# A change to a kernel

A Trainium2 kernel in raw Bass. Each change is traced through the code before it is run; then its result is given, and at the end why.

## The inputs

The reference program's inputs, by name, type and shape:

~~~text
L0_attn_a_X: float32 [8, 512, 128]
L0_attn_a_w_qkv: float32 [128, 3072]
L0_attn_a_w_kvkv: float32 [128, 4096]
L0_attn_a_w_out: float32 [1024, 128]
L0_attn_a_b_out: float32 [128]
L0_attn_b_Wq: float32 [6, 128, 128]
L0_attn_b_bq: float32 [6, 128]
L0_attn_b_Wk: float32 [6, 128, 128]
L0_attn_b_bk: float32 [6, 128]
L0_attn_b_Wv: float32 [6, 128, 128]
L0_attn_b_bv: float32 [6, 128]
L0_attn_b_Wo: float32 [6, 128, 128]
L0_attn_b_bo: float32 [6, 128]
L0_attn_b_omega: float32 [6, 8, 8]
L0_attn_b_g1: float32 [6, 128]
L0_attn_b_be1: float32 [6, 128]
L0_attn_b_W1: float32 [6, 128, 512]
L0_attn_b_bf1: float32 [6, 512]
L0_attn_b_W2: float32 [6, 512, 128]
L0_attn_b_bf2: float32 [6, 128]
L0_attn_b_g2: float32 [6, 128]
L0_attn_b_be2: float32 [6, 128]
L0_ffn_gate_w: float32 [16, 128]
L0_ffn_expert_bias: float32 [16]
L0_ffn_w_gate: float32 [16, 128, 128]
L0_ffn_w_up: float32 [16, 128, 128]
L0_ffn_w_down: float32 [16, 128, 128]
L0_ffn_shared_gate_w: float32 [128, 128]
L0_ffn_shared_up_w: float32 [128, 128]
L0_ffn_shared_down_w: float32 [128, 128]
~~~

## The kernel

This version passes the check below. Parts that the changes do not touch are left out, as marked.

~~~python
from contextlib import ExitStack
import concourse.bass as bass
import concourse.mybir as mybir
import numpy as np
F32 = mybir.dt.float32
BF16 = mybir.dt.bfloat16
F32R = mybir.dt.float32r
ALU = mybir.AluOpType
ACT = mybir.ActivationFunctionType
AX = mybir.AxisListType
P = 128
TILES = 4
SEQ = TILES * P
LN_EPS = 1e-5
STAGES = ("a", "ffn", "b", "ffn")
def norm_block(nc, mem, groups, attention, tag, loads=None):
    with ExitStack() as ctx:
        def sb(name, shape, dt=F32):
            return ctx.enter_context(nc.sbuf_tensor(tag + name, shape, dt))
# ... lines 20 to 106 left out
                            t = nc.tensor.transpose(ps_t[g % 2][:, c * P:(c + 1) * P], xn[g % 2][:, c, :], mem["ident"][:])
# ... lines 108 to 114 left out
    return sum(plan.FILLS[step].split().count(bank) for step in steps)
class Slot:
    def __init__(self, plan, steps, passed, slots, group, layer, parity, new_weights=False, build=None, final=False):
        self.plan = plan
# ... lines 119 to 125 left out
        self.parity = parity
        self.parity_in = (parity + self.shift) % 2
    def of(self, phase):
        return self.group + {"in": self.shift, "mix": 0, "out": -1}[phase]
    def fill(self, bank, step):
        plan = self.plan
        n = sum(fills(plan, p, bank) for p in self.passed) + fills(plan, self.steps[:self.steps.index(step)], bank)
        return self.slots * fills(plan, plan.SLOT, bank) + n
def pipeline(e, plan, weights_in, weights_out, body, order=None):
    def run(slot, sequence):
        for step in slot.steps if order is None else [step for step in order if plan.joins(step, slot.steps)]:
# ... lines 137 to 142 left out
    run(Slot(plan, plan.LEAD, [], 0, 0, 0, 0, new_weights=True), {"in": 0, "next": 1})
# ... lines 144 to 148 left out
        weights_out(l, slot(1, 1, final=final))
# ... lines 150 to 158 left out
    for l in range(plan.LAYERS):
        layer(l, l == plan.LAYERS - 1)
# ... lines 161 to 172 stand in the diff
    WITH = dict(rot="Ys", scale="inc")
    END = "T3 W3 inv outs".split()
    FIRST = [step for step in SLOT if step not in ("T3", "W3", "inv", "outs")]
    TAIL = [step for step in SLOT if step[0] in "STWio" and step not in ("St", "inc")]
    def joins(self, step, steps):
        return self.WITH.get(step, step) in steps
def attention_block(nc, mem, ins, B):
    H, HD, EPS = 16, 64, 1e-8
    PAIRS = H // 2
    U = 2 * TILES
    D_MAJOR = dict(q=0, k=1, kk=2, vk=4)
    TOKEN_MAJOR = slice(2 * P, 5 * P)
    plan = AttentionPlan()
    plan.B, plan.LAYERS = B, PAIRS
    with ExitStack() as ctx:
        def sb(name, shape, dt=F32):
            return ctx.enter_context(nc.sbuf_tensor("a_" + name, shape, dt))
# ... lines 190 to 193 left out
        w_o = sb("w_o", [P, P])
        x_hi, x_lo = sb("x_hi", [P, SEQ], F32R), sb("x_lo", [P, SEQ], F32R)
        qv = sb("qv", [P, TILES, 2, P])
        kkT = sb("kkT", [P, SEQ])
        k_own, k_swap = sb("k_own", [P, SEQ]), sb("k_swap", [P, SEQ])
        k_cos, k_sin = sb("k_cos", [P, SEQ]), sb("k_sin", [P, SEQ])
        y_own, y_swap = sb("y_own", [P, SEQ]), sb("y_swap", [P, SEQ])
        y_cos, y_sin = sb("y_cos", [P, SEQ]), sb("y_sin", [P, SEQ])
        state = sb("state", [P, TILES, 2, HD])
        lin = [sb(f"lin{h}", [P, TILES, 2, HD]) for h in range(2)]
        zk, zk_upto = sb("zk", [P, SEQ]), sb("zk_upto", [P, SEQ])
# ... lines 205 to 208 left out
        keys = [sb(f"keys{i}", [P, SEQ]) for i in range(2)]
        query = [sb(f"query{i}", [P, SEQ]) for i in range(2)]
        scale = [sb(f"scale{i}", [P, U]) for i in range(2)]
        neg_max = sb("neg_max", [P, U])
        shift = sb("shift", [P, U])
        row_sum = sb("row_sum", [P, U])
# ... lines 215 to 222 stand in the diff
        ps_s = ctx.enter_context(nc.psum_tensor("a_s", [P, 2, 512], F32))
        for n in range(2):
            ps[f"a{n}"], ps[f"s{n}"] = ps_a[:, n, :], ps_s[:, n, :]
        yz = ps_a[:].rearrange("p s (c a n) -> p s c a n", c=TILES, a=2)
        def by_half(tokens):
            return tokens[:].rearrange("p (c s n) -> p s c n", c=TILES, s=2)
# ... lines 229 to 236 stand in the diff
        def begin(e, names):
            for n in names.split():
                e.sem_inc(s[n], 1)
        def wait(e, name, slot, n):
            e.wait_ge(s[name], slot.of(PHASE[name]) * EVENTS[name] + (n + 1))
        def wait_filled(e, bank, slot, step):
            e.wait_ge(filled[bank], slot.fill(bank, step) + 2)
        def wait_emptied(e, bank, slot, step):
            e.wait_ge(emptied[bank], slot.fill(bank, step) + 2)
        def wait_free(e, bank, slot, step):
            e.wait_ge(emptied[bank], slot.fill(bank, step) + 1)
        def wait_staged(e, hp, slot, step=None):
# ... lines 249 to 253 left out
        def rows(h):
            return slice(h * HD, (h + 1) * HD)
        with nc.Block() as block:
            @block.sync
            def _(sp):
# ... lines 259 to 282 left out
                sp.wait_ge(w_loaded, PAIRS * 16)
                for n in ("k_swapped", "y_swapped"):
# ... lines 285 to 291 stand in the diff
                def weights_in(hp, slot):
                    pass
                def weights_out(hp, slot):
                    pass
                def body(step, slot, sequence):
                    if step in ("X", "Xn"):
                        ahead = 2 * (step == "Xn")
                        if ahead:
                            wait_filled(pool, "a1", slot, "P3")
                            pool.nop(nofuse=True)
                        x_ = sequence_of(mem["xT"], sequence["in" if step == "X" else "next"])
                        nc.gpsimd.tensor_copy(x_hi[:], x_).then_inc(s["xcopy"], 1)
# ... lines 304 to 314 stand in the diff
                        nc.gpsimd.tensor_tensor(k_sin[:], k_swap[:], mem["sin_swap"][:], ALU.mult).then_inc(s["k_sind"], 1)
                        wait(pool, "k_sind", slot, 1)
                        wait(pool, "k_cosd", slot, 1)
                        pool.nop(nofuse=True)
                        nc.gpsimd.tensor_tensor(keys[slot.parity_in][:], k_cos[:], k_sin[:], ALU.add).then_inc(s["keys"], 1)
# ... lines 320 to 326 left out
            def _(pe):
# ... lines 328 to 334 left out
                def body(step, slot, sequence):
                    def free(bank):
                        wait_free(pe, bank, slot, step)
                    def ready(bank, of):
                        wait_emptied(pe, bank, slot, of)
                    def project(bank, operands, n=512):
# ... lines 341 to 344 left out
                        t.then_inc(filled[bank], 1)
                    def project_rows(bank, name):
                        at = D_MAJOR[name] * P
                        project(bank, lambda w, x: (w[:, at:at + P], x[:]))
                    def project_tokens(bank, c):
                        project(bank, lambda w, x: (x[:, c * P:(c + 1) * P], w[:, TOKEN_MAJOR]), 3 * P)
                    tokens = tok[slot.parity_in]
                    if step == "P0":
                        if slot.new_weights:
                            pe.wait_ge(made_in, slot.layer + (2 + slot.shift))
                            pe.nop(nofuse=True)
                        wait(pe, "xcopy", slot, 2)
# ... lines 357 to 383 left out
                    elif step == "St":
# ... lines 385 to 391 left out
                                nc.tensor.matmul(ps["a2"][rows(h), c * HD:(c + 1) * HD],
                                                 tokens[:, c, 2 * P + h * HD:2 * P + (h + 1) * HD],
                                                 tokens[:, c, h * HD:(h + 1) * HD], start=True, stop=True)
                        for c in range(TILES):
                            at = (TILES - 1 + c) * HD
                            for h in range(2):
                                t = nc.tensor.matmul(ps["a2"][rows(h), at:at + HD],
                                                     tokens[rows(0), c, 2 * P + h * HD:2 * P + (h + 1) * HD],
                                                     tokens[rows(0), c, h * HD:(h + 1) * HD], start=True, stop=True)
                        t.then_inc(filled["a2"], 1)
                    elif step == "Yi":
# ... lines 403 to 426 stand in the diff
                        for c in range(TILES):
                            for r in range(4):
                                at = c * P + 32 * r
# ... lines 430 to 451 stand in the diff
                            pe.wait_ge(s["keys"], slot.of("mix") + 2)
                            pe.wait_ge(s["query"], slot.of("mix") + 2)
                        own = slice(c * P, (c + 1) * P)
# ... lines 455 to 462 stand in the diff
                                                     mem["ident16"][rows(h), half, :],
                                                     mem["future16"][rows(h), half, half * HD:P],
                                                     start=False, stop=half == 1)
                                if half:
# ... lines 467 to 484 stand in the diff
                            ready(bank, f"T{c}")
                        if c == 0:
                            free("z")
                        values = tok[slot.parity if c < TILES - 1 else 1 - slot.parity]
                        for j in range(c + 1):
                            for h in range(2):
                                t = nc.tensor.matmul(ps["z"][rows(h), c * P:(c + 1) * P],
# ... lines 492 to 494 left out
                                                     skip_group_check=True)
# ... lines 496 to 499 left out
            def _(act):
# ... lines 501 to 510 left out
                def body(step, slot, sequence):
                    def full(bank):
                        wait_filled(act, bank, slot, step)
# ... lines 514 to 518 left out
                    elif step in ("P1", "P2"):
# ... lines 520 to 522 left out
                        for n, bank in enumerate(plan.FILLS[step].split()):
                            full(bank)
                            nc.scalar.copy(tok[slot.parity_in][:, 2 * (step == "P2") + n, :],
                                           ps[bank][:, 0:3 * P]).then_inc(emptied[bank], 1)
                    elif step == "P3":
                        for dst, bank in ((k_own, "a0"), (kkT, "a1")):
                            full(bank)
                            nc.scalar.copy(dst[:], ps[bank]).then_inc(emptied[bank], 1)
                    elif step == "Ys":
                        full("a0")
# ... lines 533 to 549 stand in the diff
                        if c == 0:
                            act.wait_ge(s["inv"], slot.of("mix") + 1)
# ... lines 552 to 559 left out
            def _(dve):
# ... lines 561 to 572 left out
                def body(step, slot, sequence):
                    def full(bank):
                        wait_filled(dve, bank, slot, step)
# ... lines 576 to 586 left out
                    elif step == "St":
                        full("a2")
                        for c in range(TILES - 1):
                            if c:
                                wait(dve, "statec", slot, c)
                            nc.vector.tensor_tensor(state[:, c + 1, 0, :], ps["a2"][:, c * HD:(c + 1) * HD],
                                                    mem["state0"][:] if c == 0 else state[:, c, 0, :],
                                                    ALU.add).then_inc(s["statec"], 1)
                        wait(dve, "statec", slot, TILES - 1)
                        nc.vector.tensor_tensor(state[:, :, 1, :],
                                                ps["a2"][:, (TILES - 1) * HD:(2 * TILES - 1) * HD]
                                                .rearrange("p (c n) -> p c n", c=TILES),
                                                state[:, :, 0, :], ALU.add).then_inc(emptied["a2"], 1)
                    elif step == "Ys":
                        wait_emptied(dve, "a1", slot, "P3")
                        wait_emptied(dve, "a0", slot, "Ys")
                        nc.vector.tensor_tensor(by_half(zk), yz[:, :, :, 1, :], by_half(kkT),
                                                ALU.mult).then_inc(emptied["a1"], 1)
                        wait_emptied(dve, "a1", slot, "Ys")
                        nc.vector.tensor_tensor_scan(zk_upto[:], mem["ones"][:], zk[:], 0.0, ALU.mult,
                                                     ALU.add).then_inc(s["zk_sums"], 1)
                    elif step == "inc":
                        full("a2")
                        nc.vector.tensor_scalar(norm2[:], ps["a2"][:, 0:U], float(HD * HD), 0.0,
                                                ALU.add, ALU.max).then_inc(emptied["a2"], 1)
# ... lines 612 to 617 left out
                        nc.vector.tensor_tensor(query[slot.parity_in][:], y_cos[:], y_sin[:], ALU.add).then_inc(s["query"], 1)
# ... lines 619 to 626 left out
                    elif step[0] == "S":
# ... lines 628 to 631 left out
                        nc.vector.tensor_reduce(neg_max[:, two], ps_s[:, :, 0:(c + 1) * P], AX.X, ALU.max,
                                                negate=True).then_inc(s["negs"], 1)
                        wait(dve, "negs", slot, c + 1)
                        nc.vector.tensor_tensor(shift[:, two], neg_max[:, two], scale[slot.parity][:, two],
                                                ALU.mult).then_inc(s["shifts"], 1)
                    elif step == "W3":
# ... lines 638 to 651 stand in the diff
    LEAD = "turn project values mapq mapk keys sums S0 A0 S1".split()
    FIRST = "turn project values mapq A1 mapk keys weights sums S0 nums A0 S1".split()
# ... lines 654 to 656 left out
    DVE = "values Wo Wo_norm keys weights F1 sums S0 F2 nums F2_norm S1".split()
    WITH = dict(Wo_norm="Wo", F2_norm="F2", kz="mapk")
    FILLS = dict(weights="", turn="w0", project="w1 w0", values="n1", mapq="s0 s1", mapk="s2 s3", keys="w0 w1", sums="w0",
                 S0="s0 s1 s2 s3", S1="s0 s1 s2 s3", A0="n0", A1="n1",
                 nums="w0 n1", att="n0", Wo="n0", h1="n0", F1="s0 s1 n1 w1", F2="w1")
    def joins(self, step, steps):
        return self.WITH.get(step, step) in steps
    BANKS = ["w0", "w1", "s0", "s1", "s2", "s3", "n0", "n1"]
def transformer_block(nc, mem, ins, B):
    L, H, D, FEAT, FT = 6, 16, 8, 16, 4
    V = D + 1
    EPS = 1e-6 * FEAT
    PAIR = 2 * V
    SPAN, SPANS = P // 2, 2 * TILES
    PAD = 16
    ROOT = float(D) ** -0.25
    plan = TransformerPlan()
    plan.B, plan.LAYERS = B, L
    with ExitStack() as ctx:
        def sb(name, shape, dt=F32):
            return ctx.enter_context(nc.sbuf_tensor("t_" + name, shape, dt))
        def sem(name):
            return ctx.enter_context(nc.semaphore("t_" + name))
# ... lines 680 to 683 left out
        w_o = sb("w_o", [P, P])
# ... lines 685 to 688 left out
        rows = sb("rows", [P, 6, P])
# ... lines 690 to 697 left out
        phi_k = [sb(f"phi_k{t}", [P, SEQ]) for t in range(2)]
        kz = [sb(f"kz{t}", [P, SPANS, 2, SPAN]) for t in range(2)]
        k_tok = sb("k_tok", [P, 2, TILES, P])
        v_tok = sb("v_tok", [P, TILES, 2, H, V])
        v_pad = sb("v_pad", [P, SPANS, H // 2, 2, PAD])
        k_sum = sb("k_sum", [P, 2, SPANS - 1, PAIR])
        kv = sb("kv", [P, SPANS - 1, H, PAD])
# ... lines 705 to 712 stand in the diff
        m = {"stats": sb("stats", [P, TILES, 6]), "mean_var": sb("mean_var", [P, TILES, 2]),
             "var_eps": sb("var_eps", [P, TILES]), "rstd": sb("rstd", [P, TILES]), "xn": sb("xn", [P, TILES, P])}
# ... lines 715 to 718 left out
        own = [v_pad[SPAN * p:SPAN * (p + 1), :, :, p, :].rearrange("p (c s) k n -> p c s k n", s=2) for p in range(2)]
        ps = {k: ctx.enter_context(nc.psum_tensor("t_" + k, [P, 512], F32)) for k in plan.BANKS}
        filled = {k: sem("filled_" + k) for k in plan.BANKS}
        emptied = {k: sem("emptied_" + k) for k in plan.BANKS}
        EVENTS = dict(o_now=1, o_bias=1, phi_k=2, k_sums=3, kv=2, v_tok=1, v_pad=1, den=2, inv=2,
                      stats=8, mv=8, eps=2, rstd=2, xn=8, scaled=2, h1b=1, o_new=1)
        PHASE = {n: "in" if n in ("o_now", "phi_k", "k_sums", "kv", "v_tok", "v_pad") else "mix" if n in ("den", "inv") else "out"
# ... lines 726 to 736 left out
        with nc.Block() as block:
# ... lines 738 to 748 left out
            def begin(e, names):
                for n in names.split():
                    e.sem_inc(s[n], B + 1 if n == "o_new" else 1)
# ... lines 752 to 757 left out
            def wait(e, name, slot, n):
                e.wait_ge(s[name], slot.of(PHASE[name]) * EVENTS[name] + (n + 1 + (B if name == "o_new" else 0)))
            def wait_filled(e, bank, slot, step, n=0):
                e.wait_ge(filled[bank], slot.fill(bank, step) + (n + 2))
            def wait_emptied(e, bank, slot, step, n=0):
                e.wait_ge(emptied[bank], slot.fill(bank, step) + (n + 2))
            def wait_free(e, bank, slot, step, n=0):
                e.wait_ge(emptied[bank], slot.fill(bank, step) + (n + 1))
            def chunk(c):
                return slice(c * P, (c + 1) * P)
# ... lines 768 to 829 left out
            def _(pe):
                for k in plan.BANKS:
                    pe.sem_inc(filled[k], 1)
                def weights_in(l, slot):
                    pass
                def weights_out(l, slot):
# ... lines 836 to 841 stand in the diff
                    pe.nop(nofuse=True)
                    for u in range(SPANS):
# ... lines 844 to 871 left out
                def body(step, slot, sequence):
                    def free(bank, n=0):
                        wait_free(pe, bank, slot, step, n)
                    def ready(bank, of, n=0):
                        wait_emptied(pe, bank, slot, of, n)
# ... lines 877 to 880 left out
                            t = nc.tensor.transpose(ps["w0"][:, chunk(c)], o_now[:, c, :], mem["ident"][:])
# ... lines 882 to 895 left out
                            t = nc.tensor.matmul(ps["n1"][:, chunk(c)], oT[:, chunk(c)], w_in[:, 2, :],
                                                 start=True, stop=True)
                        t.then_inc(filled["n1"], 1)
                    elif step in ("mapq", "mapk"):
                        j = ("mapq", "mapk").index(step)
                        ready(("w1", "w0")[j], "project")
                        for t_, bank in enumerate((("s0", "s1"), ("s2", "s3"))[j]):
                            free(bank)
# ... lines 904 to 916 stand in the diff
                            ready(bank, "keys")
                        free("w0")
# ... lines 919 to 939 left out
                    elif step == "A1":
                        attend(slot, 1, slot.parity)
# ... lines 942 to 952 stand in the diff
                        free("n0")
                        for c in range(TILES):
                            t = nc.tensor.transpose(ps["n0"][:, chunk(c)], att[:, c, :], mem["ident"][:])
                        t.then_inc(filled["n0"], 1)
# ... lines 957 to 984 left out
                                t = nc.tensor.matmul(ps["w1"][:, chunk(c)], hid[f][:, chunk(c)], w_2[:, f, :],
                                                     start=f == 0, stop=f == FT - 1)
# ... lines 987 to 1013 left out
                    def full(bank):
                        wait_filled(act, bank, slot, step)
# ... lines 1016 to 1070 left out
            def _(dve):
# ... lines 1072 to 1128 left out
                def body(step, slot, sequence):
                    def full(bank):
                        wait_filled(dve, bank, slot, step)
                    if step == "values":
                        wait(dve, "v_pad", slot, 0)
                        full("n1")
                        for span, size in ((1, P), (0, SPAN)):
                            t = nc.vector.tensor_tensor(
                                v_tok[0:size, :, span, :, 0:D],
                                ps["n1"][0:size, :].rearrange("p (c h d) -> p c h d", c=TILES, h=H),
                                bv[0:size, :].rearrange("p (h d) -> p h d", h=H).unsqueeze(1)
# ... lines 1140 to 1149 stand in the diff
                        nc.vector.tensor_copy(k_sum[:, :, 0:2, :], new[:, :, 0:2, :]).then_inc(s["k_sums"], 1)
                        for c in range(1, TILES):
                            wait(dve, "k_sums", slot, c)
# ... lines 1153 to 1178 left out
                    elif step[0] == "S":
                        t_ = int(step[1])
                        for r in range(4):
                            full(f"s{r}")
                            nc.vector.tensor_tensor(mixed[t_][r][:],
                                                    ps[f"s{r}"][:].rearrange("p (u n) -> p u n", u=SPANS),
                                                    mem["upto"][:].unsqueeze(1).broadcast_to([P, SPANS, SPAN]),
                                                    ALU.mult).then_inc(emptied[f"s{r}"], 1)
                        if t_ == 1 and slot.of("in") + 2 < B:
                            second_part(slot.of("in") + 2)
# ... lines 1189 to 1205 stand in the diff
                        wait(dve, "o_bias", slot, 1)
                        full("n0")
                        nc.vector.tensor_tensor(res[:].rearrange("p c d -> p (c d)"), ps["n0"][:],
                                                o_bias[:].rearrange("p c d -> p (c d)"),
                                                ALU.add).then_inc(emptied["n0"], 1)
# ... lines 1211 to 1226 left out
                        nc.vector.tensor_tensor(res[:].rearrange("p c d -> p (c d)"), ps["w1"][:],
                                                h1b[:].rearrange("p c d -> p (c d)"),
                                                ALU.add).then_inc(emptied["w1"], 1)
# ... lines 1230 to 1245 left out
        def sb(name, shape, dt=F32):
            return ctx.enter_context(nc.sbuf_tensor(tag + name, shape, dt))
# ... lines 1248 to 1343 left out
                        t = nc.tensor.transpose(ps_t[:, c * P:(c + 1) * P], xn[:, c, :], mem["ident"][:])
# ... lines 1345 to 1363 left out
                        t = nc.tensor.transpose(ps_gate[0:E, c * P:(c + 1) * P], combine[:, c, :], mem["ident"][:])
# ... lines 1365 to 1423 left out
                def split(k):
                    w, hi, _, at = SPLITS[k]
                    nc.scalar.copy(hi[:, at], w[:, at]).then_inc(w_hi_done, 1)
# ... lines 1427 to 1508 left out
                def split(k):
                    w, hi, lo, at = SPLITS[k]
                    dve.wait_ge(w_hi_done, splits + k + 1)
                    nc.vector.tensor_tensor(lo[:, at], w[:, at], hi[:, at].bitcast(F32),
                                            ALU.subtract).then_inc(w_lo_done, 1)
# ... lines 1514 to 1635 left out
        mem = {}
# ... lines 1637 to 1693 left out
def lay_out(t):
# ... lines 1695 to 1701 left out
    f = "L0_attn_a_"
    HHD = t[f + "w_out"].shape[0]
# ... lines 1704 to 1709 stand in the diff
    a.update(tables(HD))
    f = "L0_attn_b_"
    L = t[f + "Wq"].shape[0]
# ... lines 1713 to 1715 left out
    heads, _, at = feature_places()
    omega = np.zeros((L, P // 2, 2 * P), np.float32)
    for col in range(2 * P):
        row = heads[col] % 8 * 8
        omega[:, row:row + 8, col] = t[f + "omega"][:, :, at[col]]
    a["t_omega"] = omega
    columns = [t[f + n][:, :, None] for n in ("bq", "bk", "g1", "be1")]
# ... lines 1723 to 1727 left out
    half, strip, head, sign, m = col // P, col // 32 % 4, col // 16 % 2, 1 - 2 * (col // 8 % 2), col % 8
# ... lines 1729 to 1738 left out
    ident, future = np.eye(P, dtype=f32), np.where(j > i, f32(-1e30), f32(0.0))
    bf16 = mybir.dt.np(BF16)
    key, query = i % (P // 2), j[:, :P // 2]
# ... lines 1742 to 1753 left out
        "ident16": np.tile(ident.reshape(2, HD, P).transpose(1, 0, 2), (2, 1, 1)).astype(bf16),
        "future16": np.tile(future.reshape(2, HD, P).transpose(1, 0, 2), (2, 1, 1)).astype(bf16),
# ... lines 1756 to 1768 left out
~~~

## The check

Each version is built for the chip and then run in the instruction-level simulator with its race detector on. The run must end, and the outputs must be finite and agree with the reference within bounds. A version can fail by a data race, a semaphore race, a deadlock, NaN or inf, wrong values, a read of memory that it has not written, or a refusal by the build. The simulator fills memory that was never written with NaN and refuses most reads of bytes that still belong to an earlier tile. The race detector takes semaphore waits and drains, with what follows from them, as order. Queue order serves between TensorE's matmuls and transposes, except in the row-tile case below; on another engine it does not order a compute instruction's write after an earlier compute instruction's read, whatever the distance. It also counts as data races, when nothing orders them, two engines on one PSUM bank and 32-partition quadrant, reads included; two matmuls from different row tiles of one tiling mode into one bank and quadrant; and two Pool instructions in which different Q7 cores both read or both write the same 16 partitions, the cores being counted from each operand's start partition. A wait on an engine's compute instruction covers its earlier compute instructions. Most reads of SBUF or PSUM bytes last written under another tensor's name are refused, padding included.

## Change 1, to the kernel above

~~~diff
--- before.py
+++ after.py
@@ -161,12 +161,12 @@
 def sequence_of(tokens, z):
     return tokens[:, z * SEQ:(z + 1) * SEQ] if isinstance(z, int) else tokens[:, bass.ds(z * SEQ, SEQ)]
 class AttentionPlan:
-    SLOT = ("P0 T3 S0 P1 W3 inv P2 S1 L outs T0 P3 weights T1 St Xn S2 W0 Yi W1 Ys T2 S3 W2 inc").split()
-    LEAD = "X P0 P1 P2 L P3 Xn St Yi Ys inc".split()
+    SLOT = ("P0 T3 S0 P1 W3 inv P2 S1 L outs T0 P3 weights T1 St Xn S2 W0 Yi Ya W1 Ys T2 S3 W2 inc").split()
+    LEAD = "X P0 P1 P2 L P3 Xn St Yi Ya Ys inc".split()
     ACT = "P0 T3 S0 P1 inv P2 S1 T0 P3 T1 S2 Ys T2 S3".split()
-    DVE = "W3 S0 inv S1 L outs P3 weights St S2 Ys S3 inc rot scale".split()
-    FILLS = dict(X="", Xn="", Yi="", P0="a0 a1", P1="a2 a0", P2="a1 a2", L="a0 a1", P3="a0 a1", St="a2",
-                 Ys="a0 a1", inc="a2", inv="t0", outs="a2", T0="t0", weights="", T1="t1", T2="t0 t1", T3="t0 t1",
+    DVE = "W3 S0 S1 L outs P3 weights St S2 Ys S3 inc rot scale".split()
+    FILLS = dict(X="", Xn="", Yi="", Ya="", P0="a0 a1", P1="a2 a0", P2="a1 a2", L="a0 a1", P3="a0 a1", St="a2",
+                 Ys="a0 a1", inc="a2", inv="", outs="a2 z", T0="t0 t1", weights="", T1="t0 t1", T2="t0 t1", T3="t0 t1",
                  **{f"S{c}": "s0 s1" for c in range(TILES)},
                  **{f"W{c}": "z" if c == TILES - 1 else "" for c in range(TILES)})
     BANKS = ["a0", "a1", "a2", "s0", "s1", "t0", "t1", "z"]
@@ -215,8 +215,6 @@
         inv_sum = sb("inv_sum", [P, U])
         prob = [[sb(f"prob{i}_{h}", [P, SEQ]) for h in range(2)] for i in range(2)]
         probT = [sb(f"probT{i}", [P, 2, SEQ]) for i in range(2)]
-        inv_wide = sb("inv_wide", [P, U, HD])
-        inv_rows = sb("inv_rows", [P, SEQ])
         headsT = sb("headsT", [P, SEQ])
         ps = {k: ctx.enter_context(nc.psum_tensor("a_" + k, [P, 512], F32)) for k in ("a2", "t0", "t1", "z")}
         ps_a = ctx.enter_context(nc.psum_tensor("a_a", [P, 2, 512], F32))
@@ -229,8 +227,8 @@
         filled = {k: sem("filled_" + k) for k in plan.BANKS}
         emptied = {k: sem("emptied_" + k) for k in plan.BANKS}
         EVENTS = dict(xcopy=2, k_swapped=32, k_cosd=1, k_sind=1, keys=1, y_swapped=32, y_parts=2, query=1, zk=1, zk_sums=1,
-                      statec=3, pows=1, n8=1, y_intra=1, scales=1, negs=4, shifts=4, inv=1, wide=1)
-        PHASE = {n: "mix" if n in ("negs", "shifts") else "out" if n in ("inv", "wide") else "in" for n in EVENTS}
+                      statec=3, pows=1, n8=1, y_intra=2, scales=1, negs=4, shifts=4, inv=1)
+        PHASE = {n: "mix" if n in ("negs", "shifts") else "out" if n == "inv" else "in" for n in EVENTS}
         s = {n: sem(n) for n in EVENTS}
         w_loaded, state_set = sem("w_loaded"), sem("state_set")
         made_in, made_out, w_built, wrapped = sem("made_in"), sem("made_out"), sem("w_built"), sem("wrapped")
@@ -285,7 +283,7 @@
                     sp.wait_ge(s[n], PAIRS * B * 32 + 1)
             @block.gpsimd
             def _(pool):
-                begin(pool, "xcopy k_sind keys pows wide")
+                begin(pool, "xcopy k_sind keys pows")
                 nc.gpsimd.tensor_copy(mem["xT"][:, B * SEQ:(B + 1) * SEQ], mem["xT"][:, 0:SEQ]).then_inc(wrapped, 1)
                 pool.wait_ge(wrapped, 1)
                 pool.nop(nofuse=True)
@@ -304,11 +302,6 @@
                         wait(pool, "xcopy", slot, ahead + 1)
                         pool.nop(nofuse=True)
                         nc.gpsimd.tensor_tensor(x_lo[:], x_, x_hi[:].bitcast(F32), ALU.subtract).then_inc(s["xcopy"], 1)
-                    elif step == "W3":
-                        wait(pool, "inv", slot, 1)
-                        pool.nop(nofuse=True)
-                        nc.gpsimd.tensor_copy(inv_wide[:], inv_sum[:].unsqueeze(2).broadcast_to([P, U, HD])
-                                              ).then_inc(s["wide"], 1)
                     elif step == "P3":
                         wait(pool, "k_swapped", slot, 32)
                         pool.nop(nofuse=True)
@@ -403,24 +396,31 @@
                         for half in range(2):
                             ready(f"a{half}", "P3")
                         for c in range(TILES):
-                            for half in range(2):
+                            for n in range(2):
+                                for half in range(2):
+                                    for h in range(2):
+                                        t = nc.tensor.matmul(yz[rows(h if n else 1 - h), half, c, n, :],
+                                                             tokens[rows(half), c, h * HD:(h + 1) * HD],
+                                                             lin[h][rows(half), c, n, :], start=c == 0 and n == 0, stop=False,
+                                                             skip_group_check=True)
+                        t.then_inc(s["y_intra"], 1)
+                    elif step in ("Ya", "Ys"):
+                        swapped = step == "Ys"
+                        if step == "Ya":
+                            ready("a2", "St")
+                        wait(pe, "y_intra", slot, 1 + swapped)
+                        pe.nop(nofuse=True)
+                        for c in range(TILES):
+                            for n in range(2):
+                                half = n ^ (not swapped)
                                 for h in range(2):
-                                    t = nc.tensor.matmul(yz[rows(h), half, c, :, :],
-                                                         tokens[rows(half), c, h * HD:(h + 1) * HD],
-                                                         lin[h][rows(half), c, :, :], start=c == 0, stop=False,
+                                    t = nc.tensor.matmul(yz[rows(h if n else 1 - h), half, c, n, :], state[rows(h), c, half, :],
+                                                         qv[rows(h), c, n, rows(half)], start=False, stop=False,
                                                          skip_group_check=True)
-                        t.then_inc(s["y_intra"], 1)
-                    elif step == "Ys":
-                        ready("a2", "St")
-                        wait(pe, "y_intra", slot, 1)
-                        pe.nop(nofuse=True)
-                        for half in range(2):
-                            for c in range(TILES):
-                                for h in range(2):
-                                    t = nc.tensor.matmul(yz[rows(h), half, c, :, :], state[rows(h), c, half, :],
-                                                         qv[rows(h), c, :, rows(half)], start=False, stop=c == TILES - 1,
-                                                         skip_group_check=True)
-                            t.then_inc(filled[f"a{half}"], 1)
+                                if swapped and c == TILES - 1:
+                                    t.then_inc(filled[f"a{half}"], 1)
+                        if not swapped:
+                            t.then_inc(s["y_intra"], 1)
                     elif step == "inc":
                         wait(pe, "zk_sums", slot, 1)
                         free("a2")
@@ -430,22 +430,17 @@
                                 t = nc.tensor.matmul(ps["a2"][32 * r:32 * (r + 1), 2 * c:2 * c + 2],
                                                      zk_upto[:, at:at + 32], mem["twos_own"][:], start=True, stop=True)
                         t.then_inc(filled["a2"], 1)
-                    elif step == "inv":
-                        pe.wait_ge(s["wide"], slot.of("out") + 2)
-                        free("t0")
-                        for c in range(TILES):
-                            t = nc.tensor.transpose(ps["t0"][:, c * P:(c + 1) * P],
-                                                    inv_wide[:, 2 * c:2 * c + 2, :].rearrange("p h d -> p (h d)"),
-                                                    mem["ident"][:])
-                        t.then_inc(filled["t0"], 1)
                     elif step == "outs":
-                        pe.wait_ge(emptied["z"], slot.fill("z", "inv") + 1)
                         pe.wait_ge(made_out, slot.layer + 2)
-                        free("a2")
-                        for c in range(TILES):
-                            t = nc.tensor.matmul(ps["a2"][:, c * P:(c + 1) * P], headsT[:, c * P:(c + 1) * P],
-                                                 w_o[:], start=True, stop=True)
-                        t.then_inc(filled["a2"], 1)
+                        banks = ("a2", "z")
+                        for bank in banks:
+                            free(bank)
+                        for c in range(TILES):
+                            for h, bank in enumerate(banks):
+                                t = nc.tensor.matmul(ps[bank][:, c * P:(c + 1) * P], headsT[rows(h), c * P:(c + 1) * P],
+                                                     w_o[rows(h), :], start=True, stop=True)
+                                if c == TILES - 1:
+                                    t.then_inc(filled[bank], 1)
                     elif step[0] == "S":
                         c = int(step[1])
                         if c == 0:
@@ -455,8 +450,8 @@
                         for h in range(2):
                             free(f"s{h}")
                         for h in range(2):
-                            nc.tensor.matmul(ps[f"s{h}"][:, 0:(c + 1) * P], query[slot.parity][rows(h), own],
-                                             keys[slot.parity][rows(h), 0:(c + 1) * P], start=True, stop=False)
+                            nc.tensor.matmul(ps[f"s{h}"][:, 0:(c + 1) * P], query[slot.parity][rows(1 - h), own],
+                                             keys[slot.parity][rows(1 - h), 0:(c + 1) * P], start=True, stop=False)
                         for half in range(2):
                             for h in range(2):
                                 t = nc.tensor.matmul(ps[f"s{h}"][:, c * P + half * HD:(c + 1) * P],
@@ -467,18 +462,18 @@
                                     t.then_inc(filled[f"s{h}"], 1)
                     elif step[0] == "T":
                         c = int(step[1])
-                        n = c + 1
-                        banks = plan.FILLS[step].split()
+                        for bank in ("t0", "t1"):
+                            free(bank)
                         for h in range(2):
-                            bank, at = banks[h % len(banks)], (h * n if len(banks) == 1 else 0)
                             wait_emptied(pe, f"s{h}", slot, f"S{c}") if c < TILES - 1 else wait_free(pe, f"s{h}", slot, "T3")
-                            if at == 0:
-                                free(bank)
-                            for j in range(n):
-                                t = nc.tensor.transpose(ps[bank][:, (at + j) * P:(at + j + 1) * P],
-                                                        prob[c % 2][h][:, j * P:(j + 1) * P], mem["ident"][:])
-                            if len(banks) == 2 or h == 1:
-                                t.then_inc(filled[bank], 1)
+                            for j in range(c + 1):
+                                at = (h * (c + 1) + j) * HD
+                                for half in range(2):
+                                    t = nc.tensor.transpose(ps[f"t{half}"][:, at:at + HD],
+                                                            prob[c % 2][h][rows(half), j * P:(j + 1) * P],
+                                                            mem["ident"][rows(half), rows(half)])
+                                    if h == 1 and j == c:
+                                        t.then_inc(filled[f"t{half}"], 1)
                     elif step[0] == "W":
                         c = int(step[1])
                         for bank in plan.FILLS[f"T{c}"].split():
@@ -533,17 +528,16 @@
                         full("a1")
                         nc.scalar.copy(by_half(y_own), yz[:, :, :, 0, :]).then_inc(emptied["a0"], 1)
                     elif step == "inv":
-                        full("t0")
-                        nc.scalar.copy(inv_rows[:], ps["t0"][:]).then_inc(emptied["t0"], 1)
+                        act.wait_ge(filled["z"], slot.fill("z", "inv") + 1)
+                        nc.scalar.copy(headsT[:], ps["z"][:]).then_inc(emptied["z"], 1)
                     elif step[0] == "T":
                         c = int(step[1])
-                        n, banks = (c + 1) * P, plan.FILLS[step].split()
-                        for i, bank in enumerate(banks):
-                            hs = slice(0, 2) if len(banks) == 1 else slice(i, i + 1)
-                            full(bank)
-                            nc.scalar.copy(probT[c % 2][:, hs, 0:n],
-                                           ps[bank][:, 0:2 * n // len(banks)].rearrange("p (h n) -> p h n", n=n)
-                                           ).then_inc(emptied[bank], 1)
+                        for half in range(2):
+                            full(f"t{half}")
+                            nc.scalar.copy(probT[c % 2][:, :, 0:(c + 1) * P]
+                                           .rearrange("p h (j s n) -> p h j s n", s=2, n=HD)[:, :, :, half, :],
+                                           ps[f"t{half}"][:, 0:2 * (c + 1) * HD]
+                                           .rearrange("p (h j n) -> p h j n", h=2, n=HD)).then_inc(emptied[f"t{half}"], 1)
                     elif step[0] == "S":
                         c = int(step[1])
                         wait(act, "shifts", slot, c + 1)
@@ -638,14 +632,19 @@
                         for h in range(2):
                             wait_free(dve, f"s{h}", slot, "T3")
                         nc.vector.reciprocal(inv_sum[:], row_sum[:]).then_inc(s["inv"], 1)
-                    elif step == "inv":
-                        wait_emptied(dve, "t0", slot, "inv")
-                        dve.wait_ge(filled["z"], slot.fill("z", "inv") + 1)
-                        nc.vector.tensor_tensor(headsT[:], ps["z"][:], inv_rows[:], ALU.mult).then_inc(emptied["z"], 1)
                     elif step == "outs":
-                        full("a2")
+                        wait(dve, "inv", slot, 1)
                         x4 = sequence_of(mem["x"], sequence["out"])
-                        nc.vector.tensor_tensor(x4, ps["a2"][:], x4, ALU.add).then_inc(emptied["a2"], 1)
+                        for h, bank in enumerate(("a2", "z")):
+                            full(bank)
+                            if h:
+                                wait_emptied(dve, "a2", slot, "outs")
+                            for c in range(TILES):
+                                own = slice(c * P, (c + 1) * P)
+                                t = nc.vector.scalar_tensor_tensor(x4[:, own], ps[bank][:, own],
+                                                                   inv_sum[:, 2 * c + h:2 * c + h + 1], x4[:, own],
+                                                                   ALU.mult, ALU.add)
+                            t.then_inc(emptied[bank], 1)
                 pipeline(dve, plan, weights_in, weights_out, body, plan.DVE)
 class TransformerPlan:
     SLOT = ("turn att project values Wo mapq A1 mapk h1 keys weights F1 sums S0 F2 nums A0 S1").split()
@@ -705,8 +704,8 @@
         mixed = [[sb(f"mixed{t}_{r}", [P, SPANS, SPAN]) for r in range(4)] for t in range(2)]
         num = [sb(f"num{t}", [P, SEQ]) for t in range(2)]
         o_bias = sb("o_bias", [P, TILES, P])
-        den = sb("den", [P, 2, TILES, 8])
-        inv = sb("inv", [P, 2, TILES, 8])
+        den = sb("den", [P, TILES, 2, 8])
+        inv = sb("inv", [P, TILES, 2, 8])
         att = sb("att", [P, TILES, P])
         attT = sb("attT", [P, SEQ])
         res = o_bias
@@ -836,6 +835,8 @@
                     pass
                 def strip(r):
                     return slice(32 * r, 32 * (r + 1))
+                def half_rows(half):
+                    return slice(SPAN * half, SPAN * (half + 1))
                 def scores(slot, t, parity):
                     for r in range(4):
                         wait_free(pe, f"s{r}", slot, f"S{t}")
@@ -904,13 +905,17 @@
                             nc.tensor.matmul(ps[bank][:], omega[:, chunk(t_)], proj[j][t_][:], start=True,
                                              stop=True).then_inc(filled[bank], 1)
                     elif step == "keys":
-                        for t_, bank in enumerate(("w0", "w1")):
+                        for bank in ("w0", "w1"):
+                            free(bank)
+                        for t_ in range(2):
                             wait(pe, "phi_k", slot, t_ + 1)
-                            free(bank)
                             for c in range(TILES):
-                                t = nc.tensor.transpose(ps[bank][:, chunk(c)], phi_k[t_][:, chunk(c)],
-                                                        mem["ident"][:])
-                            t.then_inc(filled[bank], 1)
+                                at = (t_ * TILES + c) * SPAN
+                                for half, bank in enumerate(("w0", "w1")):
+                                    t = nc.tensor.transpose(ps[bank][:, at:at + SPAN], phi_k[t_][half_rows(half), chunk(c)],
+                                                            mem["ident"][half_rows(half), half_rows(half)])
+                                    if t_ == 1 and c == TILES - 1:
+                                        t.then_inc(filled[bank], 1)
                     elif step == "sums":
                         wait(pe, "v_tok", slot, 1)
                         for bank in ("w0", "w1"):
@@ -942,11 +947,16 @@
                     elif step == "nums":
                         for t_ in range(2):
                             wait_free(pe, f"n{t_}", slot, "nums")
-                        for t_, bank in enumerate(("w0", "n1")):
+                        for bank in ("w0", "n1"):
                             free(bank)
-                            for c in range(TILES):
-                                t = nc.tensor.transpose(ps[bank][:, chunk(c)], num[t_][:, chunk(c)], mem["ident"][:])
-                            t.then_inc(filled[bank], 1)
+                        for c in range(TILES):
+                            for t_ in range(2):
+                                at = (2 * c + t_) * SPAN
+                                for half, bank in enumerate(("w0", "n1")):
+                                    t = nc.tensor.transpose(ps[bank][:, at:at + SPAN], num[t_][half_rows(half), chunk(c)],
+                                                            mem["ident"][half_rows(half), half_rows(half)])
+                                    if t_ == 1 and c == TILES - 1:
+                                        t.then_inc(filled[bank], 1)
                     elif step == "att":
                         for bank in ("w0", "n1"):
                             wait_free(pe, bank, slot, slot.steps[0])
@@ -1140,10 +1150,11 @@
                                 .broadcast_to([size, TILES, H, D]), ALU.add)
                             t.then_inc(*((s["v_tok"], 1) if span else (emptied["n1"], 1)))
                     elif step == "keys":
-                        for t_, bank in enumerate(("w0", "w1")):
+                        for half, bank in enumerate(("w0", "w1")):
                             full(bank)
-                            nc.vector.tensor_copy(k_tok[:, t_, :, :].rearrange("p c n -> p (c n)"),
-                                                  ps[bank][:]).then_inc(emptied[bank], 1)
+                            nc.vector.tensor_copy(k_tok[:].rearrange("p t c (s n) -> p (t c) s n", s=2, n=SPAN)[:, :, half, :],
+                                                  ps[bank][:].rearrange("p (c n) -> p c n", n=SPAN)
+                                                  ).then_inc(emptied[bank], 1)
                     elif step == "sums":
                         full("w0")
                         new = ps["w0"][:, 0:2 * (SPANS - 1) * PAIR].rearrange("p (t s n) -> p t s n", t=2, n=PAIR)
@@ -1189,17 +1200,19 @@
                         if t_ == 1 and slot.of("in") + 3 < B:
                             first_part(slot.of("in") + 3)
                     elif step == "nums":
-                        for t_, bank in enumerate(("w0", "n1")):
+                        def by_half(tile, half):
+                            return tile[:].rearrange("p c t (s k) -> p (c t) s k", s=2)[:, :, half, :]
+                        for half, bank in enumerate(("w0", "n1")):
                             full(bank)
-                            nums = ps[bank][:].rearrange("p (c k d) -> p c k d", c=TILES, d=PAD)
-                            nc.vector.tensor_scalar(den[:, t_, :, :], nums[:, :, :, D], EPS, None,
+                            nums = ps[bank][:].rearrange("p (c k d) -> p c k d", c=2 * TILES, d=PAD)
+                            nc.vector.tensor_scalar(by_half(den, half), nums[:, :, :, D], EPS, None,
                                                     ALU.add).then_inc(s["den"], 1)
-                            wait(dve, "den", slot, t_ + 1)
-                            nc.vector.reciprocal(inv[:, t_, :, :], den[:, t_, :, :]).then_inc(s["inv"], 1)
-                            wait(dve, "inv", slot, t_ + 1)
+                            wait(dve, "den", slot, half + 1)
+                            nc.vector.reciprocal(by_half(inv, half), by_half(den, half)).then_inc(s["inv"], 1)
+                            wait(dve, "inv", slot, half + 1)
                             nc.vector.tensor_tensor(
-                                att[:].rearrange("p c (t k d) -> p c t k d", t=2, k=8)[:, :, t_, :, :],
-                                nums[:, :, :, 0:D], inv[:, t_, :, :].unsqueeze(3).broadcast_to([P, TILES, 8, D]),
+                                att[:].rearrange("p c (t s k d) -> p (c t) s k d", t=2, s=2, k=4)[:, :, half, :, :],
+                                nums[:, :, :, 0:D], by_half(inv, half).unsqueeze(3).broadcast_to([P, 2 * TILES, 4, D]),
                                 ALU.mult).then_inc(emptied[bank], 1)
                     elif step == "Wo":
                         wait(dve, "xn", slot, 0)
@@ -1704,6 +1717,7 @@
     HD, pairs = 64, HHD // P
     q, k, v = (t[f + "w_qkv"][:, i * HHD:(i + 1) * HHD] for i in range(3))
     kk, vk = (t[f + "w_kvkv"][:, i * HHD:(i + 1) * HHD] for i in range(2))
+    k = k.reshape(P, pairs, 2, HD)[:, :, ::-1, :].reshape(P, HHD)
     blocks = [w.reshape(P, pairs, P).transpose(1, 0, 2) for w in (q, k, kk, v, vk)]
     a["pairs"] = np.concatenate(blocks + [t[f + "w_out"].reshape(pairs, P, P)], axis=2)
     a["b_out"] = t[f + "b_out"]
~~~

### Trace

1. Hunks in order.
- Plan: new step `Ya` (no fill); DVE drops `inv`; `inv` fills nothing; `outs` fills `a2 z`; `T0`, `T1` fill `t0 t1`.
- `inv_wide`, `inv_rows`, semaphore `wide`, and Pool's `W3` branch are removed; `y_intra` goes to 2 events.
- PE `Yi`/`Ya`/`Ys`: [64,64] matmuls into `yz` (banks `a0`, `a1`), with `n == 0` written to `rows(1 - h)`.
- PE `inv` is removed; `outs` is split per head into `a2` and `z`.
- `S`: operands come from `rows(1 - h)`.
- `T`: half-row transposes into `t0`, `t1`.
- ACT `inv` copies `z` to `headsT`; ACT `T` copy is strided.
- DVE `outs`: eight `scalar_tensor_tensor` on `x4`.
- Transformer: `den`/`inv` reshaped; `keys` and `nums` use half-row transposes, with matching evacuations.
- Host: the heads of `k` are swapped within a pair.

2. `y_intra` counts. The wait is `of("in") * 2 + n + 1`. Starting from 1 after `begin`, sequence 0 has `Yi` raising it to 2. `Ya` waits for 0+1+1 = 2 and raises it to 3; `Ys` waits for 3. Sequence 1 waits for 4 and 5, which follow from two more increments. Only PE increments it, so the counts agree.

3. Row tiles in `Yi`, `Ya`, `Ys`. Do two row tiles meet in one bank and quadrant?
- In `Yi` the operand rows are `rows(half)` and the bank is `half`, so each bank sees one row tile.
- In `Ya`, `half = n ^ 1`. For n=0 the bank is a1, output `rows(1-h)`, row tile h. For n=1 the bank is a0, output `rows(h)`, row tile h.
- In `Ys`, `half = n`. For n=0 the bank is a0, output `rows(1-h)`; for n=1 the bank is a1, output `rows(h)`.

Within each step, a given bank and 64-partition half is written by one row tile only. The changes of row tile between steps sit behind `wait(pe, "y_intra", slot, 1 + swapped)`. `filled["a0"]` fires on (c=3, n=0, h=1) and `filled["a1"]` on (c=3, n=1, h=1), the last writes to each bank.

4. Written-bits in `Yi`. `start` is set at c=0, n=0, where h=0 writes `rows(1)` and h=1 writes `rows(0)` of each bank. The Trainium skill, "PSUM — Partial Sum Buffer", states that such a matmul clears the bits of the whole bank on the quadrants it writes, so all four quadrants are cleared once. Later (c, n) pairs use columns `c*128 + n*64`, which are disjoint, and overwrite. `Ya` and `Ys` together add the state term to all four (n, half) pairs exactly once.

5. Head swap. `y_own` is the n=0 part, so head h's query lands at `rows(1-h)`. The host reversal places head h's key columns at block 1-h, so `k_own` has head h at `rows(1-h)`. `S` reads both at `rows(1 - h)` into `s{h}`, whose softmax stays under head h. The rotary tables, swap DMAs and the `lin` build are left out.

6. Bank `z` counts. Fills per slot are now `W3` and `outs`. Take a slot with k earlier fills, `filled` = `emptied` = k+1.
- `W3` raises `filled` to k+2. ACT `inv` waits for `fill("z","inv") + 1` = k+2, then raises `emptied` to k+2.
- PE `outs`, `free("z")`, waits for (k+1)+1 = k+2. This replaces the removed `emptied["z"]` wait and orders the `headsT` read after ACT's write.
- DVE `full("z")` waits for k+3, then raises `emptied` to k+3.
- `W0` of the same slot has `free("z")` = (k+2)+1 = k+3.

`W0` writes `z` only after DVE has read it. PE's order `outs … W0` and DVE's order `L outs P3` give no cycle, since DVE's `outs` needs only PE's `outs`.

7. `headsT` overwrite. ACT's next `inv` waits on `filled["z"]` from the next `W3`, a later PE instruction than the `outs` matmuls that read `headsT`. A wait on an engine's compute instruction covers its earlier compute instructions.

8. DVE `outs`. `wait(dve, "inv", slot, 1)` is `of("out") + 2`, the value Pool's removed branch used, and it orders the pointer-scalar read of `inv_sum`. For h=1 the same `x4[:, own]` is read and rewritten after `wait_emptied(dve, "a2", slot, "outs")`, which covers all four h=0 writes. The four c slices are disjoint. Is the next `reciprocal` into `inv_sum` ordered after these reads? It waits `wait_free(dve, "s{h}", slot, "T3")`, met by ACT's `S3`, which follows PE's `S3`, which follows `W0`'s wait on `emptied["z"]` from DVE's last read. That chain closes it.

Operands: one PSUM tensor, one SBUF tensor and an SBUF scalar, all starting at partition 0. The values are Σ_h (z_h·w_o[rows(h)]) · inv_sum[token, 2c+h]; tokens lie on the partitions of both operands. Row tile h writes its own bank.

9. Waits removed with DVE `inv` and PE `inv`: `emptied["t0"]`, `filled["z"]`, `wide`, `free("t0")`. All guarded `inv_rows`, `inv_wide` or the dropped `t0` fill. `act.wait_ge(s["inv"], ...)` still protects `row_sum`.

10. `T`. The input is [64,128] at `rows(half)`, the identity block starts at the same partition, and the output is [128,64] fp32. For c=3, `at` runs 0…448 and ends at 512, one bank. For c=0, `at` is 0 and 64. Bank `t{half}` sees only row tile `half`. The ACT copy maps column (h, j, n) to `probT[:, h, j*128 + half*64 + n]`, the earlier layout, with three free dimensions. `W` reads `plan.FILLS[f"T{c}"]` and now waits on both banks. Is `probT[c % 2]` overwritten early? In `SLOT`, `T2` follows `W0`, `T3` follows `W1`, `T0` follows `W2` and `T1` follows `W3`, so each `full` covers the reader.

11. Slot order: `T3 … T0 … T1 … T2` each fill both banks once, and ACT's list holds all four. ACT `inv` precedes ACT `P2`; PE has `W3` before `P2`, so the order holds.

12. Transformer `keys`. `at = (t_*4 + c)*64` ends at 512. The destination `k_tok` as `(t c) s n` at `half` receives feature `half*64 + n` of (t, c), the old layout. Both banks fill after both `phi_k` waits.

13. `nums`. `at = (2c + t_)*64`; the view is 8 groups × 4 heads × 16 = 512. `den` [P,4,2,8] as `(c t) s k` gives [P,8,4]. The `att` column is t*64 + s*32 + k*8 + d, equal to old head 4s+k. The counts for `den` and `inv` remain two each. The two halves write disjoint elements. `n1` is overwritten only after both `wait_free(pe, "n{t_}", ...)` waits. Any other use of `den` or `inv` is left out.

14. Weighing. The printed lines show no unmet wait, row-tile collision or layout mismatch. The riskiest new access is PE's write into `z` in `outs`, closed by `free(bank)` against ACT's `emptied["z"]` increment, followed by the row-tile change in `Ya`/`Ys`, closed by the `y_intra` waits. The remaining uncertainty lies in omitted lines, mainly the rotary path. The version is expected to pass.

Verdict before the run: it passes the check (chance of passing: 77 in 100).

### Result

The version failed with a data race.

~~~text
PsumBankConflict: PSUM bank conflict (core 0): PE WRITE(a_s) and the earlier PE WRITE(a_s) both use PSUM bank 6, partitions 0-31, and nothing orders them: the earlier instruction is PE instruction #173 and engine PE is only synchronized with PE instructions through #166. PSUM collision: two Tensor Engine matmuls from different row tiles (stationary operands at SBUF partitions 64 and 0, tiling mode 64x128) write the same PSUM bank quadrant (partitions 0-127 and 0-127) without ordering. The PE array runs different row tiles of one tiling mode concurrently; on trn2 this is NRT error 1004 (PSUM_COLLISION) at 4 or more fp32 columns per matmul and silently wrong sums at 1-2 columns.
Prior Instruction I-2025 :  PE Matmult wait:S[a_emptied_s1]>=1 out=[dt.float32@a_s_set:[[1024, 128], [1, 128]]] in=[dt.float32@a_keys0_set+32768:[[512, 64], [1, 128]], dt.float32@a_query0_set+32768:[[512, 64], [1, 128]]] start_tensor_calc=True stop_tensor_calc=False tile_size=(64, 128) tile_position=(64, 0) 
Current Instruction I-2027 :  PE Matmult out=[dt.float32@a_s_set:[[1024, 128], [1, 128]]] in=[dt.bfloat16@future16_set:[[256, 64], [1, 128]], dt.bfloat16@ident16_set:[[256, 64], [1, 128]]] start_tensor_calc=False stop_tensor_calc=False tile_size=(64, 128) tile_position=(0, 0) 
~~~

## Trying a fix

The conflict is in PE step `S`. The prior matmul I-2025 is the score product for h=0: `rows(1 - h)` puts `a_query0` and `a_keys0` at partition 64, hence tile_position (64, 0), and it writes the first half of `a_s`, bank `s0`. I-2026 goes to `s1`. I-2027 is the first mask product, half=0 and h=0: it takes `ident16` and `future16` at `rows(h)`, partition 0, and adds into `s0` again. No wait separates them, and queue order does not serve across row tiles. Bank `s1` has the mirrored fault. The change moved only the score operands to `rows(1 - h)`. A repair can give both products one row tile per bank. The two mask tables are tiled twice over the partitions, so `rows(1 - h)` holds identical values; moving the queries and keys back would break the head swap.

~~~diff
--- before.py
+++ after.py
@@ -456,6 +456,6 @@
                             for h in range(2):
                                 t = nc.tensor.matmul(ps[f"s{h}"][:, c * P + half * HD:(c + 1) * P],
-                                                     mem["ident16"][rows(h), half, :],
-                                                     mem["future16"][rows(h), half, half * HD:P],
+                                                     mem["ident16"][rows(1 - h), half, :],
+                                                     mem["future16"][rows(1 - h), half, half * HD:P],
                                                      start=False, stop=half == 1)
                                 if half:
~~~

Every matmul into `s0` now uses row tile 64 and every one into `s1` row tile 0, so queue order serves within each bank. The mask values, counts and space stay the same. The remaining risk is a fault this one hid: the rotary path and the reload of `w_o` are left out, and a wait on `filled["a2"]` alone would not cover the last `outs` matmul into `z`. The other printed row-tile splits agree with their banks, so passing is likely. Chance of passing: 83 in 100.

The patched version passed the check.

The run confirms that one row tile per score bank removes the conflict and that the rest of the change passes with it; the patched version was not run on a chip. The patch cures the fault: it adds no wait and gives up no part of the change. The run does not test the other hunks alone. The forecast's remark on the reload of `w_o` concerns left-out lines, and the run reported no fault there.

## Why change 1 failed

The rule that decides the case comes from the message and from the Trainium skill, "PSUM — Partial Sum Buffer": different row tiles of one tiling mode must not write one bank and quadrant unsynchronized, and queue order does not serve there. Before the change both the score and the mask matmuls used `rows(h)`, so each bank saw one row tile and queue order protected them.

On a chip the fault would do harm: that page reports error 1004 for such a pair at 4 or more fp32 columns, and these two matmuls write 128 columns each (not run on a chip).

The trace in hindsight. Step 5 visited the hunk but checked only values: "`S` reads both at `rows(1 - h)` into `s{h}`, whose softmax stays under head h." It never looked at the next PE instructions on the same bank. Step 3 asked "Do two row tiles meet in one bank and quadrant?" only for `Yi`, `Ya` and `Ys`, and steps 8 and 10 considered it for `outs` and `T`; `S` was skipped.

The hunk's last context lines and the kernel lines that follow them print the mask matmul with `start=False` and no wait before it. Setting h=0 in both `rows` expressions gives start partition 64 for the scores and 0 for the mask, both into `s0`. Step 14's statement that the printed lines show no "row-tile collision" was therefore false, and it ranked the write into `z` as riskiest instead.

Step 9 was also wrong on one wait, with no bearing on the failure: `filled["z"]` guarded DVE's read of `ps["z"]`, not `inv_rows`, `inv_wide` or `t0`, and it moved to ACT's `inv` together with that read.

To carry over. When a change moves the start partition of a matmul's operands that cover fewer than 128 rows, list every other matmul of that tiling mode that writes the same PSUM bank and quadrant, unchanged lines included, and check that each uses the same row tile or is ordered with it by a semaphore wait or a drain.
